# A change to a kernel

A Trainium2 kernel in raw Bass for eight cores. Each change is traced through the code before it is run; then its result is given, and at the end why.

## The inputs

From the reference program:

~~~python
kernel_name = 'mk_vit_tower_d1_tok_img256_r4_15c676'
~~~

The reference program's inputs, by name, type and shape, before any split over the cores:

~~~text
x: float32 [32, 64, 64, 64]
L0_tok_ln_q_w: float32 [64]
L0_tok_ln_q_b: float32 [64]
L0_tok_Wq: float32 [64, 64]
L0_tok_ln_kv_w: float32 [64]
L0_tok_ln_kv_b: float32 [64]
L0_tok_Wkv: float32 [128, 64]
L0_tok_proj_w: float32 [64, 64]
L0_tok_proj_b: float32 [64]
L0_attn_f_in_proj_w: float32 [256, 64]
L0_attn_f_in_proj_b: float32 [256]
L0_attn_f_x_proj_w: float32 [384, 128]
L0_attn_f_x_proj_b: float32 [384]
L0_attn_f_dt_bias: float32 [128]
L0_attn_f_A_log: float32 [128, 16]
L0_attn_f_D_skip: float32 [128]
L0_attn_f_out_proj_w: float32 [64, 128]
L0_attn_f_out_proj_b: float32 [64]
L0_attn_b_in_proj_w: float32 [256, 64]
L0_attn_b_in_proj_b: float32 [256]
L0_attn_b_x_proj_w: float32 [384, 128]
L0_attn_b_x_proj_b: float32 [384]
L0_attn_b_dt_bias: float32 [128]
L0_attn_b_A_log: float32 [128, 16]
L0_attn_b_D_skip: float32 [128]
L0_attn_b_out_proj_w: float32 [64, 128]
L0_attn_b_out_proj_b: float32 [64]
L0_attn_norm_w: float32 [64]
L0_attn_norm_b: float32 [64]
L0_attn_conv_w: float32 [64, 1, 3]
L0_attn_conv_b: float32 [64]
L0_ffn_gate_w: float32 [64, 16]
L0_ffn_gate_b: float32 [16]
L0_ffn_w1: float32 [16, 64, 128]
L0_ffn_w2: float32 [16, 64, 128]
L0_ffn_w3: float32 [16, 128, 64]
~~~

## The kernel

This version passes the check below. Parts that the changes do not touch are left out, as marked.

~~~python
from contextlib import contextmanager
import concourse.bass as bass
from concourse import mybir
F32 = mybir.dt.float32
F16 = mybir.dt.float16
BF16 = mybir.dt.bfloat16
ALU = mybir.AluOpType
ACT = mybir.ActivationFunctionType
AX = mybir.AxisListType
CORES = 8
BATCH, C, SIDE, STRIDE, HEADS = 32 // CORES, 64, 64, 4, 8
T = (SIDE // STRIDE) ** 2
N = STRIDE * STRIDE
PIX = N * T
HALVES = 2
STEPS = BATCH // HALVES
COLS = STEPS * T
DI, SN = 128, 16
SP = DI // HEADS
EXPERTS, HID = 16, 128
EPS = 1e-5
BANK = 512
CH = 2 * BANK
KCH = PIX // CH
RUNS = [("f", 0), ("f", 1), ("b", 0), ("b", 1)]
WIDE = HALVES * T
LANDINGS, DECAYS, STATES, HIDDENS, ACTS = 8, 8, 16, 4, 4
PAIRS = N // 2
PIECES = [(k, 2) for k in range(0, N - 2, 2)] + [(N - 2, 1), (N - 1, 1)]
PICKS = HALVES * T // 128
PE_AT = [
    {"skip": 0, "dtp": 1, "b": 2, "c": 2},
    {"skip": 1, "out": 0, "variance": 0, "xi": 1, "dtp": 2, "b": 3, "c": 3},
    {"skip": 1, "out": 0, "variance": 0, "xi": 1, "dtp": 2, "b": 3, "c": 3},
    {"skip": 1, "out": 0, "centre": 1, "variance": 1, "gate": 2, "turn": 4},
]
ACT_AT = [
# ... lines 38 to 62 stand in the diff
         ("lnq_w", 1), ("lnq_b", 1), ("lnkv_w", 1), ("lnkv_b", 1), ("proj_b", 1)]
for _d in "fb":
    PARTS += [(_d + "_win", 512), (_d + "_wx", 384), (_d + "_wo", 128 if _d == "f" else 64), (_d + "_alog", 16), (_d + "_bxi", 1),
              (_d + "_bz", 1), (_d + "_bdt", 1), (_d + "_dtb", 1), (_d + "_bB", 1), (_d + "_bC", 1),
              (_d + "_skip", 128), (_d + "_bo", 1)]
PARTS += [("norm_w", 1), ("norm_b", 1), ("conv_w", 3), ("conv_b", 1), ("gate", 32), ("gate_b", 16), ("rank", 16)]
AT, _n = {}, 0
for _name, _w in PARTS:
    AT[_name] = (_n, _w)
    _n += _w
PACKED = _n
EARLY = AT["f_win"][0]
class Core:
    def __init__(self, nc):
        self.nc = nc
        self.sems = {}
        self.weights_in = nc.alloc_semaphore("weights_in")
        self.out_written = nc.alloc_semaphore("out_written")
        self.pack = nc.alloc_sbuf_tensor("pack", [128, PACKED], F32)
        self.bsel = nc.alloc_sbuf_tensor("bsel", [128, 4 * 128], F16)
        self.rsel = nc.alloc_sbuf_tensor("rsel", [96, 4 * 128], BF16)
        self.psel = nc.alloc_sbuf_tensor("psel", [128, 4 * 128], BF16)
# ... lines 85 to 87 left out
        self.cols = nc.alloc_sbuf_tensor("cols", [128, 16], F32)
        self.neg_a = nc.alloc_sbuf_tensor("neg_a", [128, 2 * SP], F32)
        self.h = nc.alloc_sbuf_tensor("h", [128, COLS], F32)
        self.x = nc.alloc_sbuf_tensor("x_norm", [128, COLS], F32)
        self.wo_centred = nc.alloc_sbuf_tensor("wo_centred", [128, C], F32)
        self.w_raw = nc.alloc_sbuf_tensor("w_raw", [128, 2 * EXPERTS * HID], F32)
        self.ident = nc.alloc_sbuf_tensor("ident", [128, 128], F32)
        self.w3 = nc.alloc_sbuf_tensor("w3", [128, EXPERTS * C], F32)
        self.arena_words = 39200
        self.arena = nc.alloc_sbuf_tensor("arena", [128, self.arena_words], F32)
        self.psum = nc.alloc_psum_tensor("psum", [128, 8 * BANK], F32)
        self.used = 0
    def p(self, name, i=0, w=None):
        at, width = AT[name]
# ... lines 102 to 107 left out
    def stage(self):
        self.used, self.sems = 0, {}
# ... lines 110 to 113 left out
    def take(self, words, dtype=F32):
        at, self.used = self.used, self.used + words
        assert self.used <= self.arena_words, self.used
        view = self.arena[:, at:at + words]
        return view if dtype == F32 else view.bitcast(dtype)
    def bank(self, b, n=1):
        return self.psum[:, b * BANK:(b + n) * BANK]
def attention_and_tower(core, xin, params, bsel, rsel, psel, weights, out):
    nc, p, S = core.nc, core.p, core.sem
    xt = [core.take(PIX) for _ in range(STEPS)]
    scaled = core.take(3 * 128)
    xsq = core.take(PIX)
    kq = core.take(PIX)
    mean_t = core.take(8 * T)
    v = [core.take(PIX) for _ in range(STEPS)]
    rf, rf_sq, q_musq, q_rstd, q, av_sum = (core.take(T) for _ in range(6))
    musq = core.take(CH)
    rstd = [core.take(CH) for _ in range(2)]
    prob = [core.take(CH) for _ in range(STEPS)]
    gain = core.take(CH)
    hi = core.take(CH // 2, F16)
    prob16 = core.take(CH // 2, F16)
    top, den, rden = (core.take(TQ) for _ in range(3))
    slot = [core.bank(0, 2), core.bank(2, 2)]
    rows = core.bank(4, 2)
    small = core.bank(6)
    qb = core.bank(7)
    folds, fold_cols, late_folds = core.bank(4), core.bank(5), qb[:, T:]
    fold_out = small[:, 0:1]
    core.used = 0
    t = Tower(core)
    tower_sem = lambda name: core.sem("tower_" + name)
    q_bias, o_bias = core.cols[:, 0:1], core.cols[:, 2:3]
# ... lines 147 to 158 left out
        at = slot_uses.index((kind, s, c)) - 2
        return None if at < 0 else (S(slot_freed[slot_uses[at][0]]), KCH * slot_uses[at][1] + slot_uses[at][2] + 1)
    def chunk(c):
        return slice(c * CH, (c + 1) * CH)
    with nc.Block() as block:
        @block.sync
        def _(sp):
            def load_pixels(s):
                for c in range(KCH):
                    sp.dma_start(xt[s][:, chunk(c)], xin[s][:, chunk(c)]).then_inc(S(f"x_in{s}_{c}"), 16)
# ... lines 169 to 175 left out
            for kept, source in zip((core.w_raw, core.ident, core.w3), weights):
                sp.dma_start(kept[:, :], source).then_inc(core.weights_in, 16)
            tower_sync(sp, core, t, tower_sem, out)
        @block.gpsimd
        def _(pool):
            def mean(s, par):
                for c in range(KCH):
                    pool.wait_ge(S(f"x_in{s}_{c}"), 16)
                pool.wait_ge(S("rf_sum"), s)
                x = xt[par]
                pool.tensor_tensor(mean_t, x[:, 0:8 * T], x[:, 8 * T:16 * T], ALU.add).then_inc(S("mean_part"), 1)
                for i, n in enumerate((4, 2)):
                    pool.wait_ge(S("mean_part"), 3 * s + i - 2)
                    pool.tensor_tensor(mean_t[:, 0:n * T], mean_t[:, 0:n * T], mean_t[:, n * T:2 * n * T], ALU.add)\
# ... lines 190 to 193 left out
                pool.tensor_tensor(rf, mean_t[:, 0:T], mean_t[:, T:2 * T], ALU.add).then_inc(S("rf_sum"), 1)
            def weigh_prob(s):
                pool.wait_ge(S("s_exp"), s + 1)
                pool.tensor_tensor(gain, prob[s], rstd[s], ALU.mult).then_inc(S("gain"), 1)
                pool.wait_ge(S("gain"), s + 1)
                pool.wait_ge(S("inv_den"), s + 1)
                pool.tensor_tensor(by_n(prob[s]), by_n(gain), bcast_n(rden, N), ALU.mult).then_inc(S("prob"), 1)
            def halve_early(s, c):
                pool.wait_ge(S("av"), KCH * s + c + 1)
                early = by_n(v[s])[:, :, c * TQ:(c + 1) * TQ]
                pool.tensor_tensor(early[:, 0:8], early[:, 0:8], early[:, 8:16], ALU.add).then_inc(S("av_half"), 1)
# ... lines 205 to 213 left out
        def _(act):
            def pre_x(s, c):
                if s > 0 and c == 0:
                    act.wait_ge(S("sum_x2"), s)
                act.wait_ge(S(f"x_in{s}_{c}"), 16)
                act.activation(xsq[:, chunk(c)], xt[s][:, chunk(c)], ACT.Square).then_inc(S("x_sq"), 1)
            def pre_rf(s):
                act.wait_ge(S("rf_sum"), s + 1)
                act.activation(rf_sq, rf, ACT.Square, scale=1.0 / N).then_inc(S("rf_sq"), 1)
            def base(s):
                act.wait_ge(S("bias_o"), 1)
                act.activation(core.h[:, bass.ds(s * T, T)], rf, ACT.Identity, bias=o_bias, scale=1.0 / N)\
                   .then_inc(S("h_base"), 1)
            def pre_q_square(s):
                act.wait_ge(S("q_stats"), s + 1)
                act.activation(q_musq, small[:, 0:T], ACT.Square, scale=1.0 / N).then_inc(S("q_musq"), 1)
            def pre_q_rstd(s):
# ... lines 231 to 233 left out
                act.activation(q_rstd, q_rstd, ACT.Exp, scale=-0.5).then_inc(S("q_rstd"), 1)
            def pre_x_square(s):
# ... lines 236 to 238 left out
                act.activation(musq, rows, ACT.Square).then_inc(S("x_musq"), 1)
            def pre_x_rstd(s, par):
# ... lines 241 to 243 left out
                act.activation(rstd[par], rstd[par], ACT.Exp, scale=-0.5).then_inc(S("x_rstd"), 1)
            def v_out(s, c):
                act.wait_ge(S("v_mm"), KCH * s + c + 1)
                act.activation(v[s][:, c * CH:(c + 1) * CH], slot_of("v", s, c), ACT.Copy).then_inc(S("v_out"), 1)
# ... lines 248 to 250 left out
            def prob_high(s):
# ... lines 252 to 254 left out
                act.activation(hi, prob[s], ACT.Copy).then_inc(S("prob_hi"), 1)
# ... lines 256 to 285 left out
            act.activation(core.neg_a[:, 0:SP], p("f_alog"), ACT.Exp)
            act.activation(core.neg_a[:, SP:2 * SP], p("b_alog"), ACT.Exp).then_inc(S("a_exp"), 1)
# ... lines 288 to 304 left out
        def _(dve):
            def mean_first(c):
# ... lines 307 to 311 left out
                dve.tensor_tensor(mean_t[:, 0:CH], xt[0][:, chunk(0)] if c == 1 else mean_t[:, 0:CH],
                                  xt[0][:, chunk(c)], ALU.add).then_inc(S("mean_first"), 1)
            def mean_last():
                dve.wait_ge(S("mean_first"), KCH - 1)
                dve.tensor_tensor(mean_t[:, 0:2 * T], mean_t[:, 0:2 * T], mean_t[:, 2 * T:4 * T], ALU.add)\
                   .then_inc(S("mean_first"), 1)
                dve.wait_ge(S("mean_first"), KCH)
                dve.tensor_tensor(rf, mean_t[:, 0:T], mean_t[:, T:2 * T], ALU.add).then_inc(S("rf_sum"), 1)
            def scale_weights():
                dve.wait_ge(S("params_in"), 16)
                dve.tensor_scalar(scaled[:, 0:128], p("wq"), p("lnq_w"), None, ALU.mult)
                dve.tensor_scalar(scaled[:, 128:256], p("wk"), p("lnkv_w"), None, ALU.mult)
                dve.tensor_scalar(scaled[:, 256:384], p("wv"), p("lnkv_w"), None, ALU.mult).then_inc(S("fold_scaled"), 1)
            def fold():
# ... lines 326 to 329 left out
                dve.tensor_copy(core.cols[:, 1:2], fold_cols[:, 1:2])
                dve.tensor_scalar(core.cols[:, 0:1], fold_cols[:, 0:1], C ** -0.5, None, ALU.mult).then_inc(S("folded"), 1)
            def fold_out_bias():
                dve.wait_ge(S("bias_o_mm"), 1)
                dve.tensor_tensor(core.cols[:, 2:3], fold_out, p("proj_b"), ALU.add).then_inc(S("bias_o"), 1)
            def fold_late():
                dve.wait_ge(S("late_params_in"), 64)
                for i, d in enumerate("fb"):
                    dve.tensor_tensor(core.cols[:, 3 + i:4 + i], p(d + "_bdt"), p(d + "_dtb"), ALU.add)
                dve.wait_ge(S("late_fold_mm"), 1)
                dve.tensor_copy(core.wo_centred[:, :], late_folds[:, 0:C])
                dve.tensor_copy(core.cols[:, 5:6], late_folds[:, C:C + 1])
                dve.tensor_tensor(core.cols[:, 6:7], late_folds[:, C + 1:C + 2], p("b_bxi"), ALU.add)
                dve.tensor_tensor(core.cols[:, 7:8], late_folds[:, C + 2:C + 3], p("b_bz"), ALU.add)
                dve.tensor_scalar(p("b_win"), p("b_win"), p("norm_w"), None, ALU.mult)
                dve.wait_ge(S("a_exp"), 1)
                dve.tensor_scalar(core.neg_a[:, :], core.neg_a[:, :], -1.0, None, ALU.mult).then_inc(S("folded"), 1)
            def pre_q_var(s):
                dve.wait_ge(S("q_musq"), s + 1)
                dve.tensor_tensor(q_rstd, small[:, T:2 * T], q_musq, ALU.subtract).then_inc(S("q_var"), 1)
            def pre_q(s):
                dve.wait_ge(S("q_rstd"), s + 1)
                dve.wait_ge(S("q_mm"), s + 1)
                dve.tensor_tensor(qb[:, 0:T], qb[:, 0:T], q_rstd, ALU.mult).then_inc(S("q_scaled"), 1)
            def pre_x(s, par):
                dve.wait_ge(S("sum_x2"), s + 1)
                dve.wait_ge(S("x_musq"), s + 1)
                dve.tensor_tensor(rstd[par], rows, musq, ALU.subtract).then_inc(S("x_var"), 1)
            def weigh_k(s, c):
# ... lines 359 to 363 left out
                dve.tensor_tensor(kq[:, c * CH:(c + 1) * CH].rearrange("p (n t) -> p n t", t=T),
                                  slot_of("k", s, c).rearrange("p (n t) -> p n t", t=T), bcast_n(q, CH // T), ALU.mult)\
                   .then_inc(S("kq"), 1)
            def split_prob(s):
# ... lines 368 to 370 left out
                dve.scalar_tensor_tensor(prob16, hi, p("dup"), prob[s], ALU.mult, ALU.add).then_inc(S("prob16"), 1)
            def weigh_v(s, c):
# ... lines 373 to 376 left out
                dve.tensor_tensor(quarter, by_n(slot_of("p", s, c)), quarter, ALU.mult).then_inc(S("av"), 1)
            def halve_v(s, i):
# ... lines 379 to 382 left out
                dve.tensor_tensor(av_sum if i == 3 else w[:, 0:n], w[:, 0:n], w[:, n:2 * n], ALU.add)\
                   .then_inc(S("av_sum" if i == 3 else "av_part"), 1)
            def halve_first(s):
                dve.wait_ge(S("av"), KCH * (s + 1))
                late = by_n(v[s])[:, :, EARLY_HALVES[s] * TQ:T]
                dve.tensor_tensor(late[:, 0:8], late[:, 0:8], late[:, 8:16], ALU.add).then_inc(S("av_part"), 1)
                dve.wait_ge(S("av_half"), sum(EARLY_HALVES[0:s + 1]))
            def finish(s):
                dve.wait_ge(S("o_mm"), s + 1)
                dve.wait_ge(S("h_base"), s + 1)
                cols = core.h[:, bass.ds(s * T, T)]
                dve.tensor_tensor(cols, qb[:, T:2 * T], cols, ALU.add).then_inc(S("h_out"), 1)
            def scale_scores(s):
                dve.wait_ge(S("scores"), s + 1)
                dve.wait_ge(S("x_rstd"), s + 1)
                dve.tensor_tensor(prob[s], rows, rstd[s], ALU.mult).then_inc(S("s_scaled"), 1)
            def centre_scores(s):
# ... lines 400 to 402 left out
                dve.tensor_tensor(by_n(prob[s]), by_n(prob[s]), bcast_n(top, N), ALU.subtract).then_inc(S("s_centred"), 1)
            def sum_exp(s):
                dve.wait_ge(S("s_exp"), s + 1)
                dve.tensor_reduce(den, prob[s].rearrange("p (n t) -> p t n", n=N), AX.X, ALU.add).then_inc(S("s_den"), 1)
# ... lines 407 to 466 left out
        def _(pe):
            def quarters(weights, source):
                for half in range(2):
                    for g in range(4):
                        view = by_n(source)[:, half * 8:half * 8 + 8, g * TQ:(g + 1) * TQ]
                        mm = pe.matmul(rows[32 * g:32 * g + 32, half * BANK:(half + 1) * BANK], weights, view,
                                       start=True, stop=True)
                return mm
# ... lines 475 to 481 left out
            def fold_out_bias():
                pe.wait_ge(S("q_var"), 1)
                pe.matmul(fold_out, p("proj"), core.cols[:, 1:2], start=True, stop=True).then_inc(S("bias_o_mm"), 1)
            def fold_late():
# ... lines 486 to 489 left out
                for i, at in ((1, 0), (2, 256)):
                    mm = pe.matmul(late_folds[:, C + i:C + i + 1], p("b_win", at, 128), p("norm_b"), start=True, stop=True)
                mm.then_inc(S("late_fold_mm"), 1)
# ... lines 493 to 503 left out
            def pre_sum(s, par):
                pe.wait_ge(S("folded"), 1)
                for c in range(KCH):
                    pe.wait_ge(S(f"x_in{s}_{c}"), 16)
# ... lines 508 to 514 left out
            def project(weights, source, dst):
                for b in range(2):
                    mm = pe.matmul(dst[:, b * BANK:(b + 1) * BANK], weights, source[:, b * BANK:(b + 1) * BANK],
                                   start=True, stop=True)
                return mm
            def project_k(s, c):
                if s == 0 and c == 0:
                    pe.wait_ge(S("folded"), 1)
                if s == 0:
                    pe.wait_ge(S(f"x_in{s}_{c}"), 16)
# ... lines 525 to 579 left out
            tower_first(1)
            tower_first(2)
            spread_prob(1, 0)
            spread_prob(1, 1)
            spread_prob(1, 2)
            tower_first(3)
            spread_prob(1, 3)
            tower_first(4)
            finish(1)
            tower_rest()
# ... lines 590 to 596 stand in the diff
        self.soft, self.dt, self.dx, self.rest = (take(WIDE) for _ in range(4))
        self.parts = [take(WIDE // 2, BF16) for _ in range(3)]
        self.rows = [take(4 * WIDE // 2, BF16)]
        self.landing = take(LANDINGS * WIDE)
        self.decay = take(DECAYS * WIDE)
        for pair in (self.xi, self.zs, self.bm, self.cm):
            pair.append(take(WIDE))
        self.rows.append(take(4 * WIDE // 2, BF16))
# ... lines 605 to 612 stand in the diff
        self.turned = [take(T) for _ in range(2)]
        self.act_h = [take(WIDE) for _ in range(ACTS)]
        self.hidden = [take(WIDE) for _ in range(HIDDENS)]
        self.dx_bank = core.bank(0, 4)
        self.dt_rows = [core.nc.dram_tensor(f"dt_rows{r}", (DI, WIDE), F32).ap() for r in range(len(RUNS))]
        self.y_bank = [core.bank(b) for b in (4, 5)]
        self.low_bank = core.bank(6)
# ... lines 620 to 628 stand in the diff
            return bank[:, 0:T], bank[:, T:2 * T]
        return self.low_bank[:, 0:T], self.high_bank[:, 0:T]
    def out_bank(self, r):
        return self.y_bank[1] if r == 3 else self.low_bank
    def route_banks(self, j):
        bank = self.y_bank[j]
        return bank[:, 0:PICKS * EXPERTS], bank[0:HALVES * EXPERTS, T:2 * T]
    def route_tiles(self, j):
        w = PICKS * EXPERTS
        bank = self.y_bank[j]
        score, key, sent = (bank[:, w * i:w * (i + 1)] for i in (1, 2, 3))
        top, weight, ratio = (bank[:, 3 * T // 2 + PICKS * i:3 * T // 2 + PICKS * (i + 1)] for i in range(3))
        return score, key, sent, top, weight, ratio
def half(view, j):
    return view[:, j * T:(j + 1) * T]
def wide(view, n, w):
    at = n * WIDE % view.shape[-1]
    return view[:, at:at + w * WIDE]
def by_seq(view):
    return view.rearrange("p (s t) -> p s t", t=T)
def tower_tensor(pe, core, t, S):
    p, x, h = core.p, core.x[:, :], core.h[:, :]
    def centre(i):
# ... lines 652 to 656 left out
        pe.matmul(t.norm_banks(i)[0], p("center"), half(h, j), start=True, stop=True).then_inc(S("centred"), 1)
    def variance(i):
# ... lines 659 to 661 left out
        pe.matmul(t.norm_banks(i)[1], p("mean"), t.square[i % 2], start=True, stop=True).then_inc(S("variance"), 1)
    def project_in(r, name):
        d, j = RUNS[r]
        pe.wait_ge(S("x_ready"), r + 1)
        if r == 1:
            pe.wait_ge(S("c_out"), 1)
        at, bank = {"xi": (0, t.low_bank), "z": (256, t.z_bank[r])}[name]
        for q in range(HALVES):
            mm = pe.matmul(bank[:, q * T:(q + 1) * T], p(d + "_win", at + 128 * q, 128), half(x, j), start=True, stop=True)
        mm.then_inc(S(f"{name}_mm"), 1)
    def project_xi(r, name):
        d, _ = RUNS[r]
        i, bank, freed = {"dtp": (0, t.low_bank, "xi"), "b": (1, t.b_bank[r], "z" if r else "xi"), "c": (2, t.low_bank, "dt_relu")}[name]
        pe.wait_ge(S(freed), r + 1)
        pe.matmul(bank, p(d + "_wx", 128 * i, 128), t.xi[r % 2], start=True, stop=True).then_inc(S(f"{name}_mm"), 1)
    def spread_dx(r, i):
        for k in (2 * i, 2 * i + 1):
            n = SP * r + k
# ... lines 680 to 684 left out
            if n >= 4:
                pe.wait_ge(S("scan"), n - 3)
            if k < 4:
                for part in range(3):
                    mm = pe.matmul(wide(t.dx_bank, n, 1), core.psel[:, 128 * k:128 * k + 128], t.parts[part],
                                   start=(part == 0), stop=(part == 2))
                mm.then_inc(S("dx_mm"), 1)
                continue
            pe.matmul(wide(t.dx_bank, n, 1), core.rsel[:, 128 * j:128 * j + 128],
                      t.rows[r % 2][0:96, m * WIDE:(m + 1) * WIDE], start=True, stop=True).then_inc(S("dx_mm"), 1)
    def skip(r):
        d, _ = RUNS[r]
# ... lines 697 to 700 left out
        if r >= 2:
            pe.wait_ge(S("gated"), r - 1)
        pe.matmul(t.y_bank[r % 2], p(d + "_skip"), t.xi[r % 2], start=True, stop=False)
    def sum_states(r, j, first=0, last=3):
        quad = 4 * r + j
        pe.wait_ge(S("ch"), SP * r + 4 * j + last + 1)
        for m in range(first, last + 1):
            mm = pe.matmul(t.y_bank[r % 2][32 * m:32 * m + 32, :], p("ysel", 32 * j, 32),
                           wide(t.state, 4 * quad + m, 1), start=False, stop=(j == 3))
        if last == 3:
            mm.then_inc(S("y_mm"), 1)
    def project_out(r):
        d, j = RUNS[r]
        pe.wait_ge(S("gated"), r + 1)
        if r < 3:
            pe.wait_ge(S("c_out"), min(r + 2, 4))
        weights = core.wo_centred[:, :] if d == "f" else p("b_wo")
        for q in range(HALVES):
            mm = pe.matmul(t.out_bank(r)[64 * q:64 * q + 64, 0:T], weights, t.gate[:, q * T:(q + 1) * T],
                           start=True, stop=True)
        mm.then_inc(S("centred" if d == "f" else "o_mm"), 1)
    def gate_logits(j):
        pe.wait_ge(S("x_ready"), 5 + j)
        for i in range(T // 128):
            mm = pe.matmul(t.route_banks(j)[0][:, 32 * i:32 * i + 32], x[:, j * T + 128 * i:j * T + 128 * i + 128],
# ... lines 726 to 731 stand in the diff
        mm.then_inc(S("turned"), 1)
# ... lines 733 to 750 stand in the diff
        if e == 0:
            pe.wait_ge(S("turned_out"), j + 1)
        for q in range(HALVES):
            mm = pe.matmul(t.y_bank[j][64 * q:64 * q + 64, 0:T], core.w3[:, 64 * e:64 * e + 64],
                           t.hidden[n % HIDDENS][:, q * T:(q + 1) * T], start=(e == 0), stop=(e == EXPERTS - 1))
        mm.then_inc(S("expert_mm"), 1)
    def first(k):
        if k == 0:
            centre(0)
        if k == 1:
            variance(0)
# ... lines 762 to 768 left out
    def rest():
        centre(1)
        variance(1)
# ... lines 772 to 774 left out
        for r in range(4):
# ... lines 776 to 783 left out
            for k in range(PAIRS):
# ... lines 785 to 792 left out
                if k == at.get("out"):
                    project_out(r - 1)
                if k == at.get("centre"):
                    centre(4)
                if k == at.get("variance"):
                    variance(r + 1)
                if k == at.get("gate"):
                    gate_logits(0)
                if k == at.get("turn"):
                    turn_dispatch(0)
                if k == at.get("xi"):
                    project_in(r + 1, "xi")
                    project_in(r + 1, "z")
                for name in ("dtp", "b", "c"):
                    if k == at.get(name):
                        project_xi(r + 1, name)
        for e in range(EXPERTS):
            expert_in(0, e)
            if e == PE_LAST["states"]:
                sum_states(3, 3, 0, 1)
                sum_states(3, 3, 2, 2)
            if e == PE_LAST["states"] + 1:
# ... lines 815 to 817 left out
            if e == PE_LAST["out"]:
                project_out(3)
            if e == PE_LAST["centre"]:
                centre(5)
            if e == PE_LAST["variance"]:
                variance(5)
            if e == PE_LAST["gate"]:
                gate_logits(1)
            if e == PE_LAST["turn"]:
                turn_dispatch(1)
        for e in range(EXPERTS):
            expert_in(1, e)
            expert_out(EXPERTS + e - LAG)
        for n in range(2 * EXPERTS - LAG, 2 * EXPERTS):
            expert_out(n)
    return first, rest
def tower_chain(engine, t, S):
    def add_dt(r):
        engine.wait_ge(S("dt_ln"), r + 1)
        engine.wait_ge(S("dt_relu"), r + 1)
        engine.tensor_tensor(t.dt, t.dt, t.soft, ALU.add).then_inc(S("dt"), 1)
    def times_xi(r):
# ... lines 840 to 843 left out
        engine.tensor_tensor(t.dx, t.dt, t.xi[r % 2], ALU.mult).then_inc(S("dx"), 1)
    def part_rest(r):
        engine.wait_ge(S("dx_part"), 3 * r + 1)
        engine.tensor_tensor(t.rest, t.dx, t.parts[0], ALU.subtract).then_inc(S("dx_rest"), 1)
    def part_low(r):
        engine.wait_ge(S("dx_part"), 3 * r + 2)
        engine.tensor_tensor(t.parts[2], t.rest, t.parts[1], ALU.subtract).then_inc(S("dx_part"), 1)
    return add_dt, times_xi, part_rest, part_low
def tower_scalar(act, core, t, S):
    p, x = core.p, core.x[:, :]
    def square(i):
        act.wait_ge(S("centred"), i + 1)
        if i >= 2:
            act.wait_ge(S("variance"), i - 1)
        bias = core.cols[:, 5:6] if i in (2, 3) else 0.0
        act.activation(t.square[i % 2], t.norm_banks(i)[0], ACT.Square, bias=bias).then_inc(S("squares"), 1)
    def inverse_root(i):
        act.wait_ge(S("variance"), i + 1)
        if i >= 2:
            act.wait_ge(S("x_ready"), i - 1)
        act.activation(t.rstd[i % 2], t.norm_banks(i)[1], ACT.Ln, bias=EPS).then_inc(S("rstd_ln"), 1)
        act.wait_ge(S("rstd_ln"), i + 1)
        act.activation(t.rstd[i % 2], t.rstd[i % 2], ACT.Exp, scale=-0.5).then_inc(S("rstd"), 1)
    def silu_xi(r):
        d, _ = RUNS[r]
# ... lines 869 to 872 left out
        act.activation(t.xi[r % 2], t.low_bank, ACT.Silu, bias=p("f_bxi") if d == "f" else core.cols[:, 6:7])\
           .then_inc(S("xi"), 1)
    def silu_z(r):
        d, _ = RUNS[r]
        act.wait_ge(S("z_mm"), r + 1)
        if r >= 2:
            act.wait_ge(S("gated"), r - 1)
        act.activation(t.zs[r % 2], t.z_bank[r], ACT.Silu, bias=p("f_bz") if d == "f" else core.cols[:, 7:8])\
           .then_inc(S("z"), 1)
    def softplus(r):
        b_dt = core.cols[:, 3:4] if RUNS[r][0] == "f" else core.cols[:, 4:5]
# ... lines 884 to 892 left out
        act.activation(t.soft, t.soft, ACT.Exp, scale=-1.0).then_inc(S("dt_exp"), 1)
        act.wait_ge(S("dt_exp"), r + 1)
        act.activation(t.soft, t.soft, ACT.Ln, bias=1.0).then_inc(S("dt_ln"), 1)
    def plain(r, name, out, bank):
        d, _ = RUNS[r]
# ... lines 898 to 900 left out
        act.activation(out, bank, ACT.Identity, bias=p(f"{d}_b{name.upper()}")).then_inc(S(f"{name}_out"), 1)
    def part_high(r):
        act.wait_ge(S("dx"), r + 1)
        if r >= 1:
            act.wait_ge(S("dx_rows"), 48 * r)
            act.wait_ge(S("dx_mm"), SP * (r - 1) + 4)
        act.activation(t.parts[0], t.dx, ACT.Copy).then_inc(S("dx_part"), 1)
    def part_middle(r):
        act.wait_ge(S("dx_rest"), r + 1)
        act.activation(t.parts[1], t.rest, ACT.Copy).then_inc(S("dx_part"), 1)
    def decay(r, i):
        for k in (2 * i, 2 * i + 1):
            n = SP * r + k
            if k % 2 == 0:
                act.wait_ge(S(f"dt_in{n % LANDINGS}"), 16 * (n // LANDINGS + 1))
            if n >= DECAYS:
                act.wait_ge(S("scan"), n - DECAYS + 1)
            if n == 0:
                act.wait_ge(S("starts"), 1)
            at = SP * (r // 2) + 4 * (k % 4) + k // 4
            act.activation(by_seq(wide(t.decay, n, 1))[:, :, 1:T], by_seq(wide(t.landing, n, 1))[:, :, 1:T], ACT.Exp,
                           scale=core.neg_a[:, at:at + 1]).then_inc(S("decay"), 1)
    def gelu():
        act.preload_act_table_set("gelu_and_others")
# ... lines 925 to 938 stand in the diff
    def dispatch_out(j):
# ... lines 940 to 949 stand in the diff
        plain(r, "b", t.bm[r % 2], t.b_bank[r])
        if r > 0:
# ... lines 952 to 961 stand in the diff
        if k == 1:
            inverse_root(0)
        if k == 2:
            act.preload_act_table_set("silu_and_others")
            silu_xi(0)
            act.preload_act_table_set("natural_log_exp_and_others")
        if k == 3:
            softplus(0)
            split(0)
            square(1)
            inverse_root(1)
    def rest():
        for r in range(4):
            for k in range(PAIRS):
                decay(r, k)
                at = ACT_AT[r]
                if k == at.get("square"):
                    square(r + 1)
                if k == at.get("root"):
                    inverse_root(r + 1)
                if k == at.get("silu"):
                    act.preload_act_table_set("silu_and_others")
                    if r == 0:
                        silu_z(0)
                    silu_xi(r + 1)
                    silu_z(r + 1)
                    act.preload_act_table_set("natural_log_exp_and_others")
                if k == at.get("softplus"):
# ... lines 990 to 1002 stand in the diff
            if e == ACT_LAST["square"]:
                square(5)
            if e == ACT_LAST["root"]:
# ... lines 1006 to 1013 stand in the diff
                dispatch_out(1)
        for e in range(EXPERTS):
            silu_hidden(EXPERTS + e)
    return first, rest
def tower_gpsimd(pool, core, t, S):
    add_dt, times_xi, part_rest, part_low = tower_chain(pool, t, S)
    def times_c(r, k, w):
        n = SP * r + k
        pool.wait_ge(S("scan"), n + w)
        if k == 0:
# ... lines 1024 to 1033 stand in the diff
    def weigh_act(n):
        pair = n // 2
        if n % EXPERTS == 0:
            pool.wait_ge(S("d_first"), 16 * (n // EXPERTS + 1))
        else:
            pool.wait_ge(S(f"d_in{pair % 4}"), 16 * (pair // 4 + 1))
        pool.wait_ge(S("h1_act"), n + 1)
        part = t.act_h[n % ACTS]
        pool.tensor_tensor(part, part, wide(t.landing, n, 1), ALU.mult).then_inc(S("act_d"), 1)
    pool.wait_ge(core.sem("h_out"), 1)
    pool.memset(by_seq(t.decay)[:, :, 0:1], 0.0).then_inc(S("starts"), 1)
    for r in range(4):
        at = POOL_AT[r]
        for i, (k, w) in enumerate(PIECES):
            times_c(r, k, w)
            if i == at.get("dt"):
                add_dt(r + 1)
                times_xi(r + 1)
            if i == at.get("rest"):
                part_rest(r + 1)
            if i == at.get("low"):
# ... lines 1055 to 1062 stand in the diff
    add_dt, times_xi, part_rest, part_low = tower_chain(dve, t, S)
    p, x, h = core.p, core.x[:, :], core.h[:, :]
    def scale(i):
        dve.wait_ge(S("rstd"), i + 1)
        j = i % 2
        out, bias = half(x, j), 0.0
        if i in (2, 3):
            out, bias = half(x, j)[:, ::-1], core.cols[:, 5:6]
        dve.scalar_tensor_tensor(out, t.norm_banks(i)[0], bias, t.rstd[i % 2], ALU.add, ALU.mult)\
           .then_inc(S("x_ready"), 1)
    def inject(r, i):
        n = SP * r + 2 * i
# ... lines 1075 to 1077 left out
        pair = wide(t.dx_bank, n, 2).rearrange("p (k c) -> p k c", c=WIDE)
        dve.tensor_tensor(pair, pair, t.bm[r % 2].unsqueeze(1).to_broadcast([128, 2, WIDE]), ALU.mult).then_inc(S("inject"), 2)
    def scan(r, k, w):
        n = SP * r + k
# ... lines 1082 to 1085 left out
        dve.tensor_tensor_scan(wide(t.state, n, w), wide(t.decay, n, w), wide(t.dx_bank, n, w), 0.0, ALU.mult, ALU.add)\
           .then_inc(S("scan"), w)
    def gated(r):
# ... lines 1089 to 1092 left out
        dve.tensor_tensor(t.gate, t.y_bank[r % 2], t.zs[r % 2], ALU.mult).then_inc(S("gated"), 1)
    def convolve():
        dve.wait_ge(S("x_ready"), 2)
        dve.tensor_scalar(t.conv, x, p("conv_w", 1, 1), None, ALU.mult).then_inc(S("conv"), 1)
        dve.wait_ge(S("conv"), 1)
        after, before = by_seq(t.conv)[:, :, 1:T], by_seq(t.conv)[:, :, 0:T - 1]
        dve.scalar_tensor_tensor(after, by_seq(x)[:, :, 0:T - 1], p("conv_w", 0, 1), after, ALU.mult, ALU.add)\
           .then_inc(S("conv"), 1)
        dve.wait_ge(S("conv"), 2)
        dve.scalar_tensor_tensor(before, by_seq(x)[:, :, 1:T], p("conv_w", 2, 1), before, ALU.mult, ALU.add)\
           .then_inc(S("conv"), 1)
    def add_backward(r):
        j = r - 2
        dve.wait_ge(S("o_mm"), j + 1)
# ... lines 1107 to 1119 stand in the diff
    def mark(instruction):
        picks[0] += 1
        instruction.then_inc(S("route"), 1)
    def rows(view):
        return view.rearrange("p (w e) -> p w e", e=EXPERTS)
    def spread(view):
        return view.unsqueeze(2).to_broadcast([128, PICKS, EXPERTS])
    def const(view):
        return view.unsqueeze(1).to_broadcast([128, PICKS, EXPERTS])
    def logits(j):
        dve.wait_ge(S("logits_mm"), j + 1)
        mark(dve.tensor_tensor(rows(t.route_tiles(j)[0]), rows(t.route_banks(j)[0]), const(p("gate_b")), ALU.add))
    def pick_top(j, best, hot):
        score, key = t.route_tiles(j)[0:2]
        after()
        mark(dve.tensor_reduce(best, rows(score), AX.X, ALU.max))
        after()
        mark(dve.tensor_tensor(rows(key), rows(score), spread(best), ALU.is_equal))
        after()
        mark(dve.tensor_tensor(rows(key), rows(key), const(p("rank")), ALU.mult))
        after()
        mark(dve.tensor_reduce(t.pick, rows(key), AX.X, ALU.max))
        after()
        mark(dve.tensor_tensor(rows(hot), rows(key), spread(t.pick), ALU.is_equal))
    def pick_first(j):
        score, _, _, top, _, _ = t.route_tiles(j)
        pick_top(j, t.top, t.first)
        mark(dve.tensor_reduce(top, rows(score), AX.X, ALU.max))
    def pick_second(j):
        score, _, _, top, _, _ = t.route_tiles(j)
        after()
        mark(dve.scalar_tensor_tensor(score, t.first, -3e38, score, ALU.mult, ALU.add))
        pick_top(j, t.second_top, t.second)
        after()
        dve.tensor_tensor(t.gap, t.second_top, top, ALU.subtract).then_inc(S("gap"), 1)
    def weigh(j):
        _, _, sent, _, weight, ratio = t.route_tiles(j)
        dve.wait_ge(S("ratio"), j + 1)
        mark(dve.tensor_scalar(weight, t.gap, -0.5, 0.5, ALU.mult, ALU.add))
        mark(dve.tensor_scalar(ratio, t.gap, 0.5, 0.5, ALU.mult, ALU.add))
        after()
        mark(dve.tensor_tensor(rows(sent), rows(t.first), spread(weight), ALU.mult))
        after()
        mark(dve.tensor_tensor(rows(t.second), rows(t.second), spread(ratio), ALU.mult))
    def sum_dispatch(j):
        sent = t.route_tiles(j)[2]
        after()
        if j:
# ... lines 1168 to 1178 stand in the diff
    def first(k):
        if k == 0:
            scale(0)
        if k == 1:
            add_dt(0)
            times_xi(0)
        if k == 2:
            part_rest(0)
        if k == 3:
            part_low(0)
    def rest():
        scale(1)
        convolve()
        for r in range(4):
            at = DVE_AT[r]
            for k in range(PAIRS):
                inject(r, k)
                if k == at.get("gated"):
                    gated(r - 1)
                if k == at.get("scale"):
                    scale(r + 1)
                if k == at.get("second"):
                    pick_second(0)
                for piece, w in PIECES:
                    if piece // 2 == k:
                        scan(r, piece, w)
                if k == at.get("add"):
                    add_backward(2)
                if k == at.get("logits"):
                    logits(0)
                    pick_first(0)
# ... lines 1210 to 1217 stand in the diff
            if e == DVE_LAST["add"]:
                add_backward(3)
            if e == DVE_LAST["scale"]:
                scale(5)
            if e == DVE_LAST["logits"]:
                logits(1)
                pick_first(1)
            if e == DVE_LAST["second"]:
                pick_second(1)
# ... lines 1227 to 1234 stand in the diff
            if e == LAG + 1:
                add_experts(0)
        add_experts(1)
    return first, rest
def tower_sync(sp, core, t, S, out):
    def save_dt(r):
        sp.wait_ge(S("dt"), r + 1)
        sp.dma_start(t.dt_rows[r], t.dt).then_inc(S("dt_saved"), 16)
    def land_dt(r, i):
        n = SP * r + 2 * i
# ... lines 1245 to 1249 left out
        heads = t.dt_rows[r][32 * j:32 * j + 32, :].rearrange("(h m) c -> h (m c)", m=4)[:, m * WIDE:(m + 2) * WIDE]
        sp.dma_start(wide(t.landing, n, 2), heads.unsqueeze(0).to_broadcast([SN, HEADS, 2 * WIDE]))\
          .then_inc(S(f"dt_in{n % LANDINGS}"), 16)
    def stack_dx(r):
        if r >= 2:
            sp.wait_ge(S("dx_mm"), SP * (r - 1))
        for i in range(3):
            sp.wait_ge(S("dx_part"), 3 * r + i + 1)
            sp.dma_start(t.rows[r % 2][32 * i:32 * i + 32, :].rearrange("r (m c) -> r m c", m=4), t.parts[i])\
# ... lines 1259 to 1266 left out
    def save_d(j):
        sp.wait_ge(S("turned_out"), j + 1)
        sp.dma_start(t.d_rows[j].rearrange("e (q t) -> q e t", q=HALVES), t.turned[j][0:HALVES * EXPERTS, :])\
          .then_inc(S("d_saved"), 16)
    def land_d(j, i):
        pair = EXPERTS // 2 * j + i
        if i == 0:
            sp.wait_ge(S("d_saved"), 16 * (j + 1))
        if pair == 0:
            sp.wait_ge(S("decay"), SP * 4)
        if pair >= 4:
            sp.wait_ge(S("act_d"), 2 * (pair - 4) + 2)
        if i == 0:
            for e, landed in ((0, "d_first"), (1, f"d_in{pair % 4}")):
                sp.dma_start(wide(t.landing, 2 * pair + e, 1), t.d_rows[j][e:e + 1, :].to_broadcast([128, WIDE]))\
# ... lines 1282 to 1285 left out
        sp.dma_start(wide(t.landing, 2 * pair, 2), flat.unsqueeze(0).to_broadcast([128, 2 * WIDE]))\
          .then_inc(S(f"d_in{pair % 4}"), 16)
    for j in range(2):
        save_d(j)
        for i in range(EXPERTS // 2):
            land_d(j, i)
    for j in range(2):
        sp.wait_ge(S("y_added"), j + 1)
        sp.dma_start(half(out, j), half(core.h[:, :], j)).then_inc(core.out_written, 16)
    sp.wait_ge(core.out_written, 32)
def program(nc, xin, params, bsel, rsel, psel, ident, wmoe, w3, out):
    core = Core(nc)
    with core.stage():
        attention_and_tower(core, xin, params, bsel, rsel, psel, (wmoe, ident, w3), out)
def kernel(**inputs):
# ... lines 1301 to 1303 left out
    I = {k: np.asarray(v) for k, v in inputs.items()}
# ... lines 1305 to 1326 left out
    def ph(w):
        return w.reshape((HEADS, SP) + w.shape[1:]).swapaxes(0, 1).reshape((DI,) + w.shape[1:])
# ... lines 1329 to 1340 left out
    for d in "fb":
        a = {k[len("L0_attn_f_"):]: v for k, v in I.items() if k.startswith(f"L0_attn_{d}_")}
# ... lines 1343 to 1346 left out
        rows = np.concatenate([xd(xp[:DI]), nh(xp[DI:2 * DI]), nh(xp[2 * DI:])])
        pieces |= {d + "_win": np.concatenate([top(xi_w), bottom(xi_w), top(z_w), bottom(z_w)], 1),
                   d + "_wx": xd(rows.T), d + "_wo": np.concatenate([ph(a["out_proj_w"].T).T] * 2) if d == "f" else ph(a["out_proj_w"].T),
                   d + "_alog": a["A_log"].reshape(HEADS, SP, SN).transpose(2, 0, 1).reshape(SN * HEADS, SP),
# ... lines 1351 to 1355 left out
    pieces |= {"norm_w": both(I["L0_attn_norm_w"]), "norm_b": both(I["L0_attn_norm_b"]),
               "conv_w": np.concatenate([conv, conv]), "conv_b": both(I["L0_attn_conv_b"]),
               "gate": diag(I["L0_ffn_gate_w"]), "gate_b": np.tile(I["L0_ffn_gate_b"].reshape(1, -1), (128, 1)),
               "rank": np.tile(np.arange(EXPERTS, 0, -1).astype(f32).reshape(1, -1), (128, 1))}
    params = np.concatenate([pieces[name] for name, _ in PARTS], 1).astype(f32)
    x = I["x"].reshape(CORES, HALVES, STEPS, C, T // 16, STRIDE, 16, STRIDE)
# ... lines 1362 to 1364 left out
    arrays = {"xin": x[0], "params": params,
# ... lines 1366 to 1368 left out
              "w3": np.ascontiguousarray(I["L0_ffn_w3"].transpose(1, 0, 2).reshape(HID, -1))}
# ... lines 1370 to 1376 left out
    got = got.reshape(CORES, HALVES, C, STEPS, T).transpose(0, 1, 3, 4, 2)
    return got.reshape(CORES * BATCH, T, C)
~~~

## The check

Each version is built for the chip and then run in the instruction-level simulator with its race detector on. The run must end, and the outputs must be finite and agree with the reference within bounds. A version can fail by a data race, a semaphore race, a deadlock, NaN or inf, wrong values, a read of memory that it has not written, or a refusal by the build. The simulator fills memory that was never written with NaN and refuses most reads of bytes that still belong to an earlier tile.

## Change 1, to the kernel above

~~~diff
--- before.py
+++ after.py
@@ -38,25 +38,25 @@
     {"silu": 2, "softplus": 3, "parts": 5},
     {"square": 3, "root": 3, "silu": 3, "softplus": 4, "parts": 6},
     {"square": 3, "root": 3, "silu": 3, "softplus": 4, "parts": 6},
-    {"high_weights": (0, 1, 2, 3), "square": 4, "root": 4},
+    {"square": 4, "root": 4},
 ]
 DVE_AT = [
     {},
     {"gated": 1, "scale": 2},
     {"gated": 1, "scale": 2},
-    {"gated": 1, "add": 1, "scale": 3, "logits": 3, "second": 4, "weights": 4, "tokens": 5},
+    {"gated": 1, "add": 1, "scale": 3, "logits": 3, "second": 4, "weights": 4},
 ]
 POOL_AT = [
     {"dt": 2, "rest": 3, "low": 4},
     {"dt": 2, "rest": 3, "low": 4, "conv": 0},
     {"dt": 2, "rest": 3, "low": 4},
-    {"low_weights": (0, 1, 2, 3)},
+    {},
 ]
-PE_LAST = {"states": 0, "out": 1, "centre": 2, "variance": 3, "gate": 5, "turn": 9}
-ACT_LAST = {"square": 2, "root": 3, "tokens": 6, "ratio": 7, "dispatch": 9}
+PE_LAST = {"states": 1, "out": 2, "centre": 3, "variance": 3, "gate": 5, "turn": 9}
+ACT_LAST = {"square": 2, "root": 3, "ratio": 7, "dispatch": 9}
 LAG = 3
 EARLY_HALVES = (3, 2)
-DVE_LAST = {"gated": 0, "add": 1, "scale": 4, "logits": 4, "second": 5, "weights": 7, "tokens": 9}
+DVE_LAST = {"gated": 0, "add": 1, "scale": 4, "logits": 4, "second": 5, "weights": 7}
 TQ = T // 4
 PARTS = [("mean", 128), ("sum_c", 32), ("sum_d", 32), ("center", 128), ("ysel", 128), ("dup", 1),
          ("wq", 128), ("wk", 128), ("wv", 128), ("proj", 128),
@@ -590,7 +590,6 @@
 class Tower:
     def __init__(self, core):
         take = core.take
-        self.w_high, self.w_low = (take(EXPERTS * HID, F16) for _ in range(2))
         self.square = [take(T) for _ in range(2)]
         self.rstd = [take(T) for _ in range(2)]
         self.xi, self.zs, self.bm, self.cm = ([take(WIDE)] for _ in range(4))
@@ -605,8 +604,6 @@
         self.conv = take(COLS)
         self.gate = take(WIDE)
         self.state = take(STATES * WIDE)
-        self.x16_high = take(T // 2, F16)
-        self.tokens = [take(WIDE // 2, F16) for _ in range(2)]
         self.first, self.second = (take(PICKS * EXPERTS) for _ in range(2))
         self.top, self.pick, self.second_top, self.gap = (take(PICKS) for _ in range(4))
         self.dispatch = take(PICKS * EXPERTS)
@@ -620,9 +617,10 @@
         self.high_bank = core.bank(7)
         self.z_bank = [self.y_bank[1]] + [self.high_bank] * 3
         self.b_bank = [self.y_bank[0]] + [self.high_bank] * 3
-        self.h1_bank = [core.bank(b) for b in (0, 1)]
-        self.h2_bank = [core.bank(b) for b in (2, 3, 6, 7)]
+        self.h_bank = [core.bank(b, 2) for b in (0, 6, 2)]
         self.d_rows = [core.nc.dram_tensor(f"d_rows{j}", (EXPERTS, WIDE), F32).ap() for j in range(2)]
+    def h_banks(self, n):
+        return self.h_bank[n % 3].rearrange("p (q c) -> p q c", c=BANK)
     def norm_banks(self, i):
         if i in (0, 1, 5):
             bank = {0: self.y_bank[0], 1: self.high_bank, 5: self.y_bank[1]}[i]
@@ -726,6 +724,8 @@
                            p("gate"), start=True, stop=True)
         mm.then_inc(S("logits_mm"), 1)
     def turn_dispatch(j):
+        if j == 0:
+            pe.wait_ge(core.weights_in, 48)
         pe.wait_ge(S("dispatch"), j + 1)
         for i in range(T // 128):
             mm = pe.transpose(t.route_banks(j)[1][:, 128 * i:128 * i + 128], t.dispatch[:, 32 * i:32 * i + 32], core.ident[:, :])
@@ -733,18 +733,20 @@
     def expert_in(j, e):
         n = EXPERTS * j + e
         if e == 0:
-            pe.wait_ge(S("tokens"), 3 * j + 3)
+            pe.wait_ge(S("x_ready"), 5 + j)
         if n == 0:
-            pe.wait_ge(S("w_split"), len(POOL_AT[3]["low_weights"]))
-            pe.wait_ge(S("scan"), SP * 4 - 2)
-        for which, bank, name, used in ((0, t.h1_bank, "h1_mm", "h1_act"), (1, t.h2_bank, "h2_mm", "hidden")):
+            pe.wait_ge(core.weights_in, 48)
+        if n in (0, 2):
+            pe.wait_ge(S("scan"), SP * 4 - 2 + n)
+        if n >= 3:
+            pe.wait_ge(S("hidden"), n - 2)
+        for which in (0, 1):
             at = (which * EXPERTS + e) * HID
-            if n == 0 and which == 1:
-                pe.wait_ge(S("scan"), SP * 4)
-            if n >= len(bank):
-                pe.wait_ge(S(used), n - len(bank) + 1)
-            pe.matmul(bank[n % len(bank)], t.w_high[:, at:at + HID], t.tokens[j], start=True, stop=False)
-            pe.matmul(bank[n % len(bank)], t.w_low[:, at:at + HID], t.tokens[j], start=False, stop=True).then_inc(S(name), 1)
+            for q in range(HALVES):
+                side = slice(64 * q, 64 * q + 64)
+                mm = pe.matmul(t.h_banks(n)[:, q, which * T:(which + 1) * T], core.w_raw[side, at:at + HID],
+                               x[side, j * T:(j + 1) * T], start=True, stop=True)
+        mm.then_inc(S("h_mm"), 1)
     def expert_out(n):
         j, e = divmod(n, EXPERTS)
         pe.wait_ge(S("hidden"), n + 1)
@@ -925,14 +927,6 @@
         act.wait_ge(S("conv"), 3)
         act.activation(t.conv, t.conv, ACT.Gelu, bias=p("conv_b")).then_inc(S("conv_gelu"), 1)
         act.preload_act_table_set("natural_log_exp_and_others")
-    def tokens_high(j):
-        act.wait_ge(S("x_ready"), 5 + j)
-        if j:
-            act.wait_ge(S("tokens"), 3)
-        act.activation(t.x16_high, half(x, j), ACT.Copy).then_inc(S("x16_high"), 1)
-        for q in range(HALVES):
-            act.activation(t.tokens[j][0:64, q * T:(q + 1) * T], x[64 * q:64 * q + 64, j * T:(j + 1) * T], ACT.Copy)\
-               .then_inc(S("tokens"), 1)
     def ratio_tanh(j):
         act.wait_ge(S("gap"), j + 1)
         act.activation(t.gap, t.gap, ACT.Tanh, scale=0.5).then_inc(S("ratio"), 1)
@@ -940,10 +934,10 @@
         act.wait_ge(S("turned"), j + 1)
         act.activation(t.turned[j][0:HALVES * EXPERTS, :], t.route_banks(j)[1], ACT.Copy).then_inc(S("turned_out"), 1)
     def silu_hidden(n):
-        act.wait_ge(S("h1_mm"), n + 1)
+        act.wait_ge(S("h_mm"), n + 1)
         if n >= ACTS:
             act.wait_ge(S("hidden"), n - ACTS + 1)
-        act.activation(t.act_h[n % ACTS], t.h1_bank[n % 2], ACT.Silu).then_inc(S("h1_act"), 1)
+        act.activation(by_seq(t.act_h[n % ACTS]), t.h_banks(n)[:, :, 0:T], ACT.Silu).then_inc(S("h1_act"), 1)
     def split(r):
         if r == 0:
             part_high(r)
@@ -952,10 +946,6 @@
             part_high(r)
         plain(r, "c", t.cm[r % 2], t.low_bank)
         part_middle(r)
-    def high_weights(i, n):
-        cols = slice(i * 2 * EXPERTS * HID // n, (i + 1) * 2 * EXPERTS * HID // n)
-        act.wait_ge(core.weights_in, 48)
-        act.activation(t.w_high[:, cols], core.w_raw[:, cols], ACT.Copy).then_inc(S("w_high"), 1)
     def first(k):
         if k == 0:
             square(0)
@@ -990,13 +980,10 @@
                     softplus(r + 1)
                 if k == at.get("parts"):
                     split(r + 1)
-                if k in at.get("high_weights", ()):
-                    high_weights(k, len(at["high_weights"]))
             if r == 0:
                 gelu()
         act.preload_act_table_set("silu_and_others")
         ratio_tanh(0)
-        tokens_high(0)
         dispatch_out(0)
         for e in range(EXPERTS):
             silu_hidden(e)
@@ -1006,8 +993,6 @@
                 act.preload_act_table_set("natural_log_exp_and_others")
                 inverse_root(5)
                 act.preload_act_table_set("silu_and_others")
-            if e == ACT_LAST["tokens"]:
-                tokens_high(1)
             if e == ACT_LAST["ratio"]:
                 ratio_tanh(1)
             if e == ACT_LAST["dispatch"]:
@@ -1024,10 +1009,6 @@
             pool.wait_ge(S("c_out"), r + 1)
         part = wide(t.state, n, w).rearrange("p (k c) -> p k c", c=WIDE)
         pool.tensor_tensor(part, part, t.cm[r % 2].unsqueeze(1).to_broadcast([128, w, WIDE]), ALU.mult).then_inc(S("ch"), w)
-    def low_weights(i, n):
-        cols = slice(i * 2 * EXPERTS * HID // n, (i + 1) * 2 * EXPERTS * HID // n)
-        pool.wait_ge(S("w_high"), i + 1)
-        pool.tensor_tensor(t.w_low[:, cols], core.w_raw[:, cols], t.w_high[:, cols], ALU.subtract).then_inc(S("w_split"), 1)
     def add_conv():
         pool.wait_ge(S("conv_gelu"), 1)
         pool.tensor_tensor(core.h[:, :], core.h[:, :], t.conv, ALU.add).then_inc(S("conv_added"), 1)
@@ -1055,8 +1036,6 @@
                 part_low(r + 1)
             if i == at.get("conv"):
                 add_conv()
-            if i in at.get("low_weights", ()):
-                low_weights(i, len(at["low_weights"]))
     for n in range(2 * EXPERTS):
         weigh_act(n)
 def tower_vector(dve, core, t, S):
@@ -1107,13 +1086,6 @@
         dve.wait_ge(S("conv_added"), 1)
         dve.scalar_tensor_tensor(half(h, j), t.out_bank(r)[:, 0:T][:, ::-1], p("b_bo"), half(h, j), ALU.add, ALU.add)\
            .then_inc(S("h_out"), 1)
-    def tokens_low(j):
-        dve.wait_ge(S("x16_high"), j + 1)
-        for q in range(HALVES):
-            rows = slice(64 * q, 64 * q + 64)
-            low = dve.tensor_tensor(t.tokens[j][64:128, q * T:(q + 1) * T], x[rows, j * T:(j + 1) * T],
-                                    t.x16_high[rows, :], ALU.subtract)
-        low.then_inc(S("tokens"), 1)
     picks = [0]
     def after():
         dve.wait_ge(S("route"), picks[0])
@@ -1168,11 +1140,12 @@
             dve.wait_ge(S("turned"), j)
         dve.tensor_tensor(t.dispatch, sent, t.second, ALU.add).then_inc(S("dispatch"), 1)
     def gate_hidden(n):
-        dve.wait_ge(S("h2_mm"), n + 1)
+        dve.wait_ge(S("h_mm"), n + 1)
         dve.wait_ge(S("act_d"), n + 1)
         if n >= HIDDENS:
             dve.wait_ge(S("expert_mm"), n - HIDDENS + 1)
-        dve.tensor_tensor(t.hidden[n % HIDDENS], t.h2_bank[n % 4], t.act_h[n % ACTS], ALU.mult).then_inc(S("hidden"), 1)
+        dve.tensor_tensor(by_seq(t.hidden[n % HIDDENS]), t.h_banks(n)[:, :, T:2 * T], by_seq(t.act_h[n % ACTS]), ALU.mult)\
+           .then_inc(S("hidden"), 1)
     def add_experts(j):
         dve.wait_ge(S("expert_mm"), EXPERTS * (j + 1))
         dve.tensor_tensor(half(h, j), t.y_bank[j][:, 0:T], half(h, j), ALU.add).then_inc(S("y_added"), 1)
@@ -1210,8 +1183,6 @@
                 if k == at.get("weights"):
                     weigh(0)
                     sum_dispatch(0)
-                if k == at.get("tokens"):
-                    tokens_low(0)
         for e in range(EXPERTS):
             if e == DVE_LAST["gated"]:
                 gated(3)
@@ -1227,8 +1198,6 @@
             if e == DVE_LAST["weights"]:
                 weigh(1)
                 sum_dispatch(1)
-            if e == DVE_LAST["tokens"]:
-                tokens_low(1)
             gate_hidden(e)
         for e in range(EXPERTS):
             gate_hidden(EXPERTS + e)
~~~

### Trace

**Step 1. The hunks, in order.**
- Tables: `high_weights`, `low_weights` and `tokens` entries go. In `PE_LAST`, `states` moves 0→1, `out` 1→2, `centre` 2→3, and `variance` stays 3.
- `Tower.__init__`: `w_high` and `w_low` (2 × 2048 words at the arena's front), `x16_high` and two `tokens` go, so later tiles move down.
- PSUM: `h_bank` is bank pairs (0,1), (6,7), (2,3) by `n % 3`, viewed `[128, 2, 512]`.
- `turn_dispatch(0)` waits `weights_in` 48.
- `expert_in`: four fp32 matmuls with K=64 read `core.w_raw` and `x`; one increment of `h_mm`.
- `silu_hidden` and `gate_hidden` use 3-D views and `h_mm`.
- `tokens_high`, `tokens_low`, `high_weights`, `low_weights` and their calls go.

**Step 2. Arena aliasing.** The tower shares the arena with attention, and `tower_first` runs while half-step 1 is live. With T=256 and WIDE=512 the new layout in words is: `square` 0, `rstd` 512, `xi/zs/bm/cm[0]` 1024–3072, `soft` 3072, `dt` 3584, `dx` 4096, `rest` 4608, `parts` 5120–5888, `rows[0]` –6912, `landing` –11008, `decay` –15104, second pair –17152, `rows[1]` –18176, `conv` –18688, `gate` –19200, `state` –27392. Attention has `xt[0]` 0–4096, `xt[1]` –8192, `scaled` –8576, `xsq` –12672, `kq` –16768, `mean_t` –18816, `v` –27008, then the small tiles.

Does `square(0)` hit live pixels? It lands in `xt[0]`. It waits `centred`, and `centre(0)` waits `h_out` of step 0, which needs k, v and scores of step 0. `xt[0]` is dead by then.

**Step 3. Early writes above 4096.** `dx`, `rest`, `parts`, `rows[0]` and `landing` fall on `xt[1]`, `scaled` and part of `xsq`. All follow `dt`, hence `dtp_mm` on the PE. The printed tail of the PE program from `tower_first(1)` on has only `spread_prob(1, c)`, `finish(1)` and tower calls, so every projection and sum of step 1 is issued earlier. MATMULs start and complete in program order according to the Trainium skill's TensorE page, so those reads end before `dtp_mm`. The pool's `mean(1, ...)` read of `xt[1]` is upstream of `rf_sum`, the q chain and `pre_q(1)` on DVE. These overlaps are ordered.

**Step 4. The memset.** `pool.memset(by_seq(t.decay)[:, :, 0:1], 0.0)` now lands in `xsq` and `kq`. The pool queue has `weigh_prob(1)` before it, waiting `s_exp` 2; that follows `scale_scores(1)`, which waits `scores` 2 and `x_rstd` 2, the latter behind `sum_x2` 2. Both tiles are consumed. The exact pool call order is in lines left out, though `tower_gpsimd` needs those results. `state`, `conv` and `gate` are written only after `x_ready` 2 or later, thus after attention.

**Step 5. PSUM handover.** `dx_bank` holds scan n in bank n % 4. For n=0 the wait is `scan` ≥ 62: pieces 60 and 61 are done, banks 0 and 1 free, while DVE may still read 2 and 3. For n=2 it is `scan` ≥ 64, freeing banks 2 and 3. n=1 has no wait of its own on banks 6 and 7. Their last users are `norm_banks(4)`: ACT reads bank 7 before `rstd`, and `scale(4)` reads bank 6 and raises `x_ready` to 5. `add_backward(2)` reads bank 6 earlier still, ahead of `centre(4)`. `expert_in(0,0)` waits `x_ready` ≥ 5, and later users (`out_bank(3)`, `norm_banks(5)`, routes) sit in banks 4 and 5.

**Step 6. Reuse and reader conflicts.** n=3 waits `hidden` ≥ 1, n=4 waits ≥ 2, n=31 waits ≥ 29; each means `gate_hidden(n-3)` has finished. Could ACT and DVE read one bank together? `gate_hidden(n)` waits `act_d` n+1, and `weigh_act(n)` waits `h1_act` n+1, so the Silu read has ended.

**Step 7. Row tiles.** K=64 puts q=0 on rows 0–63 and q=1 on rows 64–127. The skill's PSUM page warns that different row tiles may not write one bank together. Here q picks the bank: q=0 writes the first, q=1 the second, for both `which`. Each output is 256 columns with `start=True, stop=True`; clearing bits does not erase the other half's data.

**Step 8. Values.** Formerly K=128 stacked 64 high and 64 low token rows against the same weights, so `w_raw` must hold the weights in both halves. `w_raw[64q:64q+64]` against `x[64q:...]` therefore gives the same product. Columns (q,t) match `by_seq`. `x` half 0 is not rewritten after `scale(4)`; `scale(5)` writes half 1, and `expert_in(1,0)` waits `x_ready` 6. `gate_hidden` takes one PSUM operand; multi-bank reads are allowed.

**Step 9. Removed waits.** `w_split` implied that `w_raw`, `ident` and `w3` were loaded. `turn_dispatch(0)` and `expert_in(0,0)` both wait `weights_in` 48, the full total of three DMAs. PE's `w3` reads follow.

**Step 10. Cycles.** PE e=0,1,2 needs no `hidden`. Lines 815–817, which finish the states at e=2, are left out. `gated(3)` at DVE e=0 waits for `y_mm` from there; `project_out(3)` at e=2 waits `gated`; `expert_in(0,3)` needs only `gate_hidden(0)`, which follows `gated(3)`. DVE e=1 `add_backward(3)` is fed by e=2. At e=3 `centre(5)` precedes `variance(5)`; ACT's `square(5)` after `silu_hidden(2)` feeds it, and `inverse_root(5)` needs `h_mm` 4 beforehand. DVE e=4 runs `scale(5)` and `logits(1)`, waiting for PE e=5, whose `hidden` ≥ 3 is met. `weigh(1)` at DVE e=7 waits ACT's `silu_hidden(7)`, needing `h_mm` 8, hence `hidden` ≥ 5: met. PE e=9 needs `hidden` ≥ 7, done at DVE e=6. `gate_hidden(4)` needs `expert_out(0)`; LAG=3 puts that at PE e=3. `weigh(0)` needs ACT past `decay(3,7)`, which needs `scan` 56; DVE has reached 58. No cycle forms.

**Step 11. Weighing.** No fault was met. The riskiest access is the second expert's unguarded write to banks 6 and 7, closed by `pe.wait_ge(S("x_ready"), 5 + j)`; the shifted arena is next, closed by the PE order before `tower_first(1)` and `s_exp` on the pool. Remaining doubt lies in omitted lines. The forecast is that it passes.

Verdict before the run: it passes the check (chance of passing: 88 in 100).

### Result

The version passed the check.

## Why change 1 passed

A near version failed with a data race:

~~~text
PsumBankConflict: PSUM bank conflict (core 0): PE WRITE(psum) and the earlier PE WRITE(psum) both use PSUM bank 0, partitions 0-31, and nothing orders them: the earlier instruction is PE instruction #321 and engine PE is only synchronized with PE instructions through #316. PSUM collision: two Tensor Engine matmuls from different row tiles (stationary operands at SBUF partitions 0 and 64, tiling mode 64x128) write the same PSUM bank quadrant (partitions 0-127 and 0-127) without ordering. The PE array runs different row tiles of one tiling mode concurrently; on trn2 this is NRT error 1004 (PSUM_COLLISION) at 4 or more fp32 columns per matmul and silently wrong sums at 1-2 columns.
[cut]
~~~

From that version to this one (the hunks that bear on the fault; 3 others are left out):

~~~diff
--- before.py
+++ after.py
@@ -618,7 +618,8 @@
         self.z_bank = [self.y_bank[1]] + [self.high_bank] * 3
         self.b_bank = [self.y_bank[0]] + [self.high_bank] * 3
-        self.h1_bank = [core.bank(b) for b in (0, 1)]
-        self.h2_bank = [core.bank(b) for b in (2, 3, 6, 7)]
+        self.h_bank = [core.bank(b, 2) for b in (0, 6, 2)]
         self.d_rows = [core.nc.dram_tensor(f"d_rows{j}", (EXPERTS, WIDE), F32).ap() for j in range(2)]
+    def h_banks(self, n):
+        return self.h_bank[n % 3].rearrange("p (q c) -> p q c", c=BANK)
     def norm_banks(self, i):
         if i in (0, 1, 5):
@@ -736,18 +737,15 @@
         if n == 0:
             pe.wait_ge(core.weights_in, 48)
-            pe.wait_ge(S("scan"), SP * 4)
-        if n >= 2:
-            pe.wait_ge(S("h1_act"), n - 1)
-        if n >= 4:
-            pe.wait_ge(S("hidden"), n - 3)
-        banks = (t.h1_bank[n % 2], t.h2_bank[n % 4])
-        for which, q in ((0, 0), (1, 1), (0, 1), (1, 0)):
+        if n in (0, 2):
+            pe.wait_ge(S("scan"), SP * 4 - 2 + n)
+        if n >= 3:
+            pe.wait_ge(S("hidden"), n - 2)
+        for which in (0, 1):
             at = (which * EXPERTS + e) * HID
-            side = slice(64 * q, 64 * q + 64)
-            mm = pe.matmul(banks[which][:, q * T:(q + 1) * T], core.w_raw[side, at:at + HID], x[side, j * T:(j + 1) * T],
-                           start=True, stop=True)
-            if (which, q) == (0, 1):
-                mm.then_inc(S("h1_mm"), 1)
-        mm.then_inc(S("h2_mm"), 1)
+            for q in range(HALVES):
+                side = slice(64 * q, 64 * q + 64)
+                mm = pe.matmul(t.h_banks(n)[:, q, which * T:(which + 1) * T], core.w_raw[side, at:at + HID],
+                               x[side, j * T:(j + 1) * T], start=True, stop=True)
+        mm.then_inc(S("h_mm"), 1)
     def expert_out(n):
         j, e = divmod(n, EXPERTS)
~~~

Using two K=64 matmuls, one per `q`, puts `q` = 0 on stationary partitions 0–63 and `q` = 1 on 64–127. These are two row tiles that the PE array can run concurrently. The PSUM page and the message give the same rule: different row tiles of one tiling mode may not write one bank quadrant unordered.

The near version wrote `banks[which][:, q * T:(q + 1) * T]`, so both values of `q` shared a bank at different columns. In its order `((0, 0), (1, 1), (0, 1), (1, 0))`, the first and third matmuls write the same `h1_bank`. Nothing waits between them, and the one in between goes elsewhere. The message names bank 0 and partitions 0 and 64, so those two are the likely pair. Disjoint columns do not help.

Here `t.h_banks(n)[:, q, which * T:(which + 1) * T]` makes `q` choose the bank and `which` the columns. Both matmuls in a bank therefore come from the same row tile. Reuse keeps that mapping and also waits: `pe.wait_ge(S("hidden"), n - 2)` follows the last reader of expert n - 3. The first uses of the pairs are covered by `scan` 62 for banks 0 and 1, `x_ready` 5 for 6 and 7, and `scan` 64 for 2 and 3.

The passing version on a chip: not run.

The trace in hindsight. The forecast was right. Step 7 decided it: "q picks the bank" is the very difference from the near version, although step 11 ranked the first write to banks 6 and 7 and the shifted arena as riskier.



The recount agrees: `state` ends at word 27392, `scan` 62 frees banks 0 and 1, expert 31 waits for `hidden` 29, and `decay` 63 needs `scan` 56 while 58 is reached.

Step 3 rests on left-out PE lines, step 4 on the left-out pool order, step 8 on inferring the layout of `w_raw`, and step 10 on left-out state sums, `gated` waits and the first-phase `expert_out` call. The pass settles these doubts for the simulator only.

To carry over. When a K=128 matmul is replaced by two K=64 matmuls on partitions 0–63 and 64–127, check that the index choosing the row tile also chooses the PSUM bank or quadrant, or that a wait or an explicit drain separates the writes. Disjoint columns of one bank quadrant are not enough.
